# A change to a kernel

A Trainium2 kernel in Tile. Each change is traced through the code before it is run; then its result is given, and at the end why.

## The inputs

From the reference program:

~~~python
kernel_name = 'mk_cond_seq_d2_seqx_r2_d6ee20'
~~~

The reference program's inputs, by name, type and shape:

~~~text
x: float32 [4, 1024, 512]
cond_1024: float32 [4, 512]
mask_BxSxSx11_ik0: int32 [4, 1024, 1024, 11]
L0_cond_W_self: float32 [512, 1024]
L0_cond_b_self: float32 [512]
L0_cond_w_bias: float32 [11]
L0_cond_b_bias: float32 []
L0_cond_Wq: float32 [2, 512, 512]
L0_cond_bq: float32 [2, 512]
L0_cond_Wk: float32 [2, 512, 512]
L0_cond_bk: float32 [2, 512]
L0_cond_Wout: float32 [2, 16, 32, 512]
L0_cond_bout: float32 [2, 512]
L1_cond_W_mod: float32 [512, 3072]
L1_cond_b_mod: float32 [3072]
L1_cond_W_qkv: float32 [512, 3072]
L1_cond_W_out: float32 [1024, 512]
L1_cond_b_out: float32 [512]
L1_cond_W1: float32 [512, 2048]
L1_cond_b1: float32 [2048]
L1_cond_W2: float32 [2048, 512]
L1_cond_b2: float32 [512]
~~~

## The kernel

This version passes the check below. Parts that the changes do not touch are left out, as marked.

~~~python
from contextlib import ExitStack
import numpy as np
import concourse.bacc as bacc
import concourse.bass as bass
import concourse.tile as tile
from concourse import mybir
from concourse._compat import with_exitstack
from concourse.bass_utils import run_bass_kernel_spmd
from concourse.masks import make_identity
F32 = mybir.dt.float32
I32 = mybir.dt.int32
AF = mybir.ActivationFunctionType
ALU = mybir.AluOpType
AX = mybir.AxisListType
PSUM = bass.MemoryType.PSUM
P = 128
S = 1024
F = 512
FC = F // P
NT = S // P
GH, GD, NG, NL = 16, 32, 20, 11
GHC = P // GD
GCH = GH // GHC
NEG = 9000000000000000.0
H, D = 16, 64
INNER = H * D
MLP = 2048
MC = MLP // P
NGRP = 4
EPS = 1e-05
# ... lines 31 to 57 left out
):
    nc = tc.nc
    B = cond.shape[0]
    NTA = B * NT
    KV = B * NG
    def row(ap):
        return ap.unsqueeze(0)
    def evac(k, o, i):
        if k % 2 == 0:
            nc.scalar.copy(o, i)
        else:
            nc.vector.tensor_copy(o, i)
    cst = ctx.enter_context(tc.tile_pool(name="cst", bufs=1))
    ident = cst.tile([P, P], F32, name="ident")
    make_identity(nc, ident)
    eps = cst.tile([P, 1], F32, name="eps")
    nc.vector.memset(eps, EPS)
    def one_hot(k, b):
        return ident[32 * k : 32 * k + B, 32 * k + b : 32 * k + b + 1].to_broadcast([B, P])
    N_VEC = FC + 2 * FC + 2 * FC + MC + 6 * FC
    V_SELF, V_K, V_Q, V_1, V_MOD = 0, FC, 3 * FC, 5 * FC, 5 * FC + MC
    vecs = cst.tile([P, N_VEC], F32, name="vecs")
    modT = cst.tile([P, 4 * FC, B], F32, name="modT")
    SH_A, SC_A, SH_M, SC_M = 0, FC, 2 * FC, 3 * FC
    gates = cst.tile([P, F], F32, name="gates")
    mv1 = cst.tile([P, NTA, 2], F32, name="mv1")
    mv2 = cst.tile([P, NTA, 2], F32, name="mv2")
    rs1 = cst.tile([P, NTA], F32, name="rs1")
    rs2 = cst.tile([P, NTA], F32, name="rs2")
    def statistics(xt, mv, pool):
        st = pool.tile([P, 6], F32, name="st", tag="st", bufs=2)
        nc.vector.bn_stats(st, xt)
        nc.vector.bn_aggr(mv, st)
    def rstd(rs, mv, a, b):
        nc.scalar.activation(rs[:, a:b], mv[:, a:b, 1], AF.Sqrt, bias=eps)
        nc.vector.reciprocal(rs[:, a:b], rs[:, a:b])
    def spread(k, b, pg):
        nc.tensor.matmul(pg, lhsT=one_hot(k, b), rhs=gates[32 * k : 32 * k + B, :], start=True, stop=True)
        return pg
    x1d = [tc.dram_tile([P, F], F32, name=f"x1d{i}") for i in range(NTA)]
    x2d = [tc.dram_tile([P, F], F32, name=f"x2d{i}") for i in range(NTA)]
    with ExitStack() as gctx:
        KC0 = GH * 2 * NG // P
        HF = GH * NG
        gp = gctx.enter_context(tc.tile_pool(name="gp", bufs=1))
        kp = gp.tile([P, B, FC, 2 * HF], F32, name="kp")
        qbB = gp.tile([P, B, 2 * HF], F32, name="qbB")
        vb = gp.tile([P, B, KC0, P], F32, name="vb")
        qrB = gp.tile([P, B, F], F32, name="qrB")
        bsB = gp.tile([P, F], F32, name="bsB")
        wx = gp.tile([P, FC, F], F32, name="wx")
        scT = gp.tile([P, FC, 32], F32, name="scT")
        wb = gp.tile([P, NL], F32, name="wb")
        bb = gp.tile([P, 1], F32, name="bb")
        bmB = gp.tile([P, F], F32, name="bmB")
        boB = gp.tile([P, F], F32, name="boB")
        with ExitStack() as sctx:
            sp = sctx.enter_context(tc.tile_pool(name="sp", bufs=1))
            sps = sctx.enter_context(tc.tile_pool(name="sps", bufs=4, space=PSUM))
            mps = sctx.enter_context(tc.tile_pool(name="mps", bufs=2, space=PSUM))
            vcq = sp.tile([KV, 2 * F], F32, name="vcq")
            cnd = sp.tile([B, F], F32, name="cnd")
# ... lines 120 to 124 left out
            wq_in = sp.tile([P, FC, F], F32, name="wq_in")
            for t, src in ((wx, w_selfT[:F]), (wq_in, w_selfT[F:])):
                nc.sync.dma_start(t, src.rearrange("(c p) f -> p c f", p=P))
            rows = sp.tile([N_VEC, P], F32, name="rows")
# ... lines 129 to 137 left out
            for d in range(2):
                for src in (gwkT, gwq, gwoT):
                    t = sp.tile([P, FC, F], F32, name=f"w{d}", tag=f"w{len(ws)}")
                    nc.sync.dma_start(t, src[d].rearrange("(c p) f -> p c f", p=P))
                    ws.append(t)
            gboB = sp.tile([KV, 2, F], F32, name="gboB")
# ... lines 144 to 148 left out
            pv = sps.tile([P, F], F32, name="pv", tag="s")
            nc.tensor.transpose(pv[:, :N_VEC], rows, ident[:N_VEC, :N_VEC])
            nc.vector.tensor_copy(vecs, pv[:, :N_VEC])
            silu = sp.tile([B, F], F32, name="silu")
            nc.scalar.activation(silu, cnd, AF.Silu)
            condT = sp.tile([P, FC, B], F32, name="condT")
            nc.vector.memset(scT, 0.0)
            for t, src in ((condT, cnd), (scT[:, :, :B], silu)):
                pc = sps.tile([P, FC, B], F32, name="pc", tag="s")
# ... lines 158 to 160 left out
            pq = sps.tile([P, F], F32, name="pq", tag="s")
# ... lines 162 to 165 left out
            qrows = sp.tile([B, F], F32, name="qrows")
            nc.vector.tensor_copy(qrows, pq[:B])
            for b in range(B):
                pr = sps.tile([P, F], F32, name="pr", tag="s")
                nc.tensor.matmul(pr, lhsT=one_hot(0, b), rhs=qrows, start=True, stop=True)
                evac(b, qrB[:, b, :], pr)
            nz = sp.tile([KV, 1], F32, name="nz")
# ... lines 173 to 175 left out
            vcqT = sp.tile([P, 2 * FC, KV], F32, name="vcqT")
            for h in range(2):
                pt = sps.tile([P, FC, P], F32, name="pt", tag="s")
# ... lines 179 to 182 left out
            sfT = sp.tile([P, FC, KV], F32, name="sfT")
            for c in range(FC):
                pf = sps.tile([P, F], F32, name="pf", tag="s")
# ... lines 186 to 197 left out
            spr = sp.tile([KV, B, 2, GH, 2, NG], F32, name="spr")
# ... lines 199 to 205 left out
            own = sp.tile([P, KC0, GHC, GD], F32, name="own")
# ... lines 207 to 220 left out
            for d in range(2):
                wk, wq, wo = ws[3 * d : 3 * d + 3]
                pk = sps.tile([P, GCH, KV], F32, name="pk", tag="s")
# ... lines 224 to 232 left out
                po = sps.tile([P, F], F32, name="pvr", tag="s")
# ... lines 234 to 237 left out
                v = sp.tile([KV, F], F32, name="vrow", tag="vrow", bufs=2)
                nc.vector.tensor_tensor(v, po[:KV], gboB[:, d, :], ALU.add)
                vrow.append(v)
                kh = sp.tile([P, GCH, KV], F32, name="kh", tag="kh", bufs=2)
# ... lines 242 to 247 left out
                kbd = sp.tile([P, GCH, B, GHC, NG], F32, name="kbd", tag="kbd", bufs=2)
# ... lines 249 to 254 left out
                def placed(t, c):
                    return t.rearrange("p b (h d m) -> p b h d m", d=2, m=NG)[:, :, c * GHC : (c + 1) * GHC, d, :]
                for c in range(GCH):
                    flat = kbd[:, c].rearrange("p b h m -> p (b h m)")
                    for f in range(FC):
                        pw = sps.tile([P, B, GHC, NG], F32, name="pw", tag="s")
# ... lines 261 to 268 left out
                    pb = sps.tile([P, B, GHC, NG], F32, name="pb", tag="s")
# ... lines 270 to 277 left out
            for b in range(B):
                pv2 = mps.tile([P, KC0, P], F32, name="pv2", tag="m")
# ... lines 280 to 289 left out
        rp = ctx.enter_context(tc.tile_pool(name="rp", bufs=1, side="right", reuse_waits="tile"))
        qp = ctx.enter_context(tc.tile_pool(name="qp", bufs=1, side="right", reuse_waits="tile"))
        VB = 4
        xl, hT, wqk, wv, qT, kT, w1g, part = {}, {}, {}, {}, {}, {}, {}, {}
        NORM = ((x1d, mv1, rs1, SH_A, SC_A), (x2d, mv2, rs2, SH_M, SC_M))
        def norm_load(st, k):
            for i in range(k * VB, (k + 1) * VB):
                t = rp.tile([P, F], F32, name="xl", tag="xl", bufs=VB)
                nc.sync.dma_start(t, NORM[st][0][i])
                xl[st, i] = t
        def norm_row(st, i):
            _, mv, rs, _, _ = NORM[st]
            nc.vector.tensor_scalar(
                xl[st, i], xl[st, i], mv[:, i, 0:1], rs[:, i : i + 1], ALU.subtract, ALU.mult
            )
        def norm_rows(st, k):
            for i in range(k * VB, (k + 1) * VB):
                norm_row(st, i)
        def norm_T(st, k, c, bank, on_act=True):
# ... lines 309 to 312 left out
            elif c == 0:
                hT[st, k] = rp.tile([P, FC, VB * P], F32, name="hT", tag="hT", bufs=2)
# ... lines 315 to 324 left out
        def load_w(held, key, tag, src, cols):
            t = rp.tile([P, FC, 2, P], F32, name=tag, tag=tag, bufs=1 if tag == "wv" else 2)
            for k, col in enumerate(cols):
                nc.sync.dma_start(t[:, :, k, :], src[:, col : col + P].rearrange("(c p) f -> p c f", p=P))
            held[key] = t
        def load_qk(b, gp):
            load_w(wqk, (b, gp), "wqk", w_qkv, (gp * P, INNER + gp * P))
        def load_v(b, g):
            col = 2 * INNER + g * 2 * P
            load_w(wv, (b, g), "wv", w_qkv, (col, col + P))
        def load_w1(i, tag):
            load_w(w1g, i, tag, w1, (i * P, MLP // 2 + i * P))
        def mm_qk(b, gp, k, n, half, bank):
            held = (qT, kT)[k]
            if (b, gp) not in held:
                held[b, gp] = qp.tile([P, S], F32, name="qk"[k] + "T", tag="qk"[k] + "T", bufs=2)
# ... lines 341 to 357 left out
        HB = F // 2
        def sums_a(e, o, a11, a12, a21, a22):
            e.tensor_tensor(o[0], a21, a22, ALU.add)
            e.tensor_tensor(o[1], o[0], a11, ALU.subtract)
            e.tensor_tensor(a21, a11, a21, ALU.subtract)
            e.tensor_tensor(o[2], a12, o[1], ALU.subtract)
        def sums_b(e, o, b11, b12, b21, b22):
            e.tensor_tensor(o[0], b12, b11, ALU.subtract)
            e.tensor_tensor(o[1], b22, o[0], ALU.subtract)
            e.tensor_tensor(b12, b22, b12, ALU.subtract)
            e.tensor_tensor(o[2], b21, o[1], ALU.subtract)
        def seven(get, short, lhs, rhs, nk, room, done, nq=2, view=lambda t: t):
# ... lines 370 to 372 left out
            def product(t, which, fresh=False):
                for q in range(nq):
                    for k in range(nk):
                        nc.tensor.matmul(
                            t[:, q * width : (q + 1) * width],
                            lhsT=lhs(which, q, k),
                            rhs=rhs(which, q, k),
                            start=(fresh and q == 0 and k == 0),
                            stop=(k == nk - 1),
                            skip_group_check=True,
                        )
            def keep_c():
                s5.append(short())
                nc.scalar.copy(s5[0], c)
            def start_d():
                nc.vector.tensor_tensor(d, b, s5[0], ALU.add)
            def last():
                s6 = room()
                nc.vector.tensor_tensor(s6, view(b), view(s5[0]), ALU.add)
                done(1, 1, s6)
            return {
                "a": (lambda: product(a, 0, True), lambda: nc.scalar.copy(b, a)),
                "c": (lambda: product(c, 4, True), keep_c),
                "b": (lambda: product(b, 5), start_d),
                "a2": (lambda: product(a, 1), lambda: done(0, 0, a)),
                "b2": (lambda: product(b, 6), last),
                "d": (lambda: product(d, 2), lambda: done(0, 1, d)),
                "b3": (lambda: product(b, 3), lambda: done(1, 0, b)),
            }
        def with_four(**kw):
            parts = seven(**kw)
            def step(n):
                for f in parts[n]:
                    f()
            return [lambda n=n: step(n) for n in ("a", "c", "b", "a2", "b2", "d", "b3")]
        later = []
        def with_two(**kw):
            parts = seven(**kw)
            def step(names, order):
                for n in names:
                    parts[n][0]()
                later.extend(parts[n][1] for n in order)
            return [
                lambda names=names, order=order: step(names, order)
                for names, order in (("ca", "ca"), (("b", "a2"), ("a2", "b")), (("b2", "d"), ("b2", "d")), (("b3",), ("b3",)))
            ]
        ex, tx = {}, {}
        PIECE = {0: (0, 0), 1: (0, 1), 3: (1, 1), 6: (1, 0)}
        SUM_A, SUM_B = {4: 0, 5: 1, 2: 2}, {4: 0, 5: 1, 3: 2}
        def weight_sums(e, key, w, home):
            ex[key] = home()
            o = [ex[key][:, k * HB : (k + 1) * HB].rearrange("p (c f) -> p c f", c=2) for k in range(3)]
            sums_a(e, o, w[:, :2, 0, :], w[:, 2:, 0, :], w[:, :2, 1, :], w[:, 2:, 1, :])
        def of_weights(key, w, which, c):
            if which in SUM_A:
                at = SUM_A[which] * HB + c * P
                return ex[key][:, at : at + P]
            h, f = PIECE[which]
            return w[:, 2 * f + c, h, :]
        def row_sums(b):
            tx[b] = xp.tile([P, 6, F], F32, name="tx", tag="tx")
# ... lines 434 to 436 left out
            def one():
                nc.vector.tensor_tensor(o[0], b12, b11, ALU.subtract)
                nc.vector.tensor_tensor(o[1], b22, o[0], ALU.subtract)
            def two(k, e=nc.gpsimd):
                if k == 0:
                    e.tensor_tensor(b12, b22, b12, ALU.subtract)
                else:
                    e.tensor_tensor(o[2], b21, o[1], ALU.subtract)
            return one, two
        def of_rows(b, which, c):
            if which in SUM_B:
                return tx[b][:, 2 * SUM_B[which] + c, :]
            f, r = {0: (0, 0), 1: (1, 0), 2: (1, 1), 6: (0, 1)}[which]
            return hT[0, 2 * b + r][:, 2 * f + c, :]
        hs, hx = {}, {}
        def mlp_rows():
            h = hT[1, 0]
            if "mlp" not in tx:
                tx["mlp"] = xp.tile([P, 6, F], F32, name="tx", tag="tx")
            o = [tx["mlp"][:, k, :].rearrange("p (c r) -> p c r", c=2) for k in range(3)]
            sums_b(nc.gpsimd, o, h[:, :2, :HB], h[:, :2, HB:], h[:, 2:, :HB], h[:, 2:, HB:])
        def mlp_weights(e, i, home):
            weight_sums(e, i, w1g[i], home)
        def up_lhs(p):
            return lambda which, q, c: of_weights(2 * p + q, w1g[2 * p + q], which, c)
        def up_rhs(which, q, c):
            if which in SUM_B:
                return tx["mlp"][:, SUM_B[which], c * HB : (c + 1) * HB]
            f, r = {0: (0, 0), 1: (1, 0), 2: (1, 1), 6: (0, 1)}[which]
            return hT[1, 0][:, 2 * f + c, r * HB : (r + 1) * HB]
        def hidden(p, i, j):
            k = 2 * (2 * j + i)
            return hs[p][:, k : k + 2, :].rearrange("p q r -> p (q r)")
        def gelu(p, i, j, t):
            o = hidden(p, i, j)
            for q in (1, 0):
                m = i * MC // 2 + 2 * p + q
                cols = slice(q * HB, (q + 1) * HB)
                nc.scalar.activation(o[:, cols], t[:, cols], AF.Gelu, bias=vecs[:, V_1 + m : V_1 + m + 1])
        def up_sums(p):
            h = [hs[p][:, 2 * k : 2 * k + 2, :] for k in range(4)]
            sums_a(nc.vector, [hx[p][:, k] for k in range(3)], *h)
        ctx.enter_context(tc.manual_schedule())
        wp = gctx.enter_context(tc.tile_pool(name="wp", bufs=2, reuse_waits="tile"))
        ps = gctx.enter_context(tc.tile_pool(name="ps", bufs=1, space=PSUM))
        xs, adjs, xT, nzs, pfs, pas, sf, sfT2, msk, wts, att_t, softs = ({} for _ in range(12))
        def g_load(i):
            xs[i] = wp.tile([P, F], F32, name="xs", tag="xs", bufs=7)
            nc.sync.dma_start(xs[i], x[i * P : (i + 1) * P, :])
            adjs[i] = wp.tile([P, 2, NG * NL], I32, name="a", tag="a", bufs=2)
            for d in range(2):
                nc.sync.dma_start(adjs[i][:, d, :], adj[d, i * P : (i + 1) * P, :])
        def g_sum(i):
            nzs[i] = wp.tile([P, 1], F32, name="nz", tag="nz", bufs=4)
            junk = wp.tile([P, F], F32, name="junk", tag="junk", bufs=1)
            nc.scalar.activation(junk, xs[i], AF.Copy, accum_out=nzs[i])
        def opened(t):
            nc.tensor.matmul(t, lhsT=ident, rhs=wx[:, 0, : t.shape[-1]], start=True, stop=True)
        def g_start(i):
            pfs[i] = ps.tile([P, F], F32, name="pf", tag="pf", bufs=2)
            if i < 2:
                opened(pfs[i])
            nz = nzs.pop(i)
            nc.vector.tensor_scalar(nz, nz, 0.0, None, ALU.not_equal)
            nc.vector.scalar_tensor_tensor(pfs[i], qrB[:, i // NT, :], nz, bsB, ALU.mult, ALU.add)
        def g_startscores(i):
            pas[i] = ps.tile([P, 2, F], F32, name="pa", tag="pa")
            if i == 0:
                for n in range(2):
                    opened(pas[i][:, n, :])
            nc.scalar.copy(pas[i][:, :, :HF], qbB[:, i // NT, :].rearrange("p (n k) -> p n k", n=2))
        def g_xT(i):
            pt = ps.tile([P, FC, P], F32, name="pt", tag="tr")
            for c in range(FC):
                nc.tensor.transpose(pt[:, c, :], xs[i][:, c * P : (c + 1) * P], ident)
            xT[i] = wp.tile([P, FC, P], F32, name="xT", tag="xT")
            nc.scalar.copy(xT[i], pt)
        def g_self(i):
            for c in range(FC):
                nc.tensor.matmul(
                    pfs[i], lhsT=xT[i][:, c, :], rhs=wx[:, c, :], start=False, stop=(c == FC - 1),
                    skip_group_check=True,
                )
            del xT[i]
        def g_selfout(i):
            sf[i] = wp.tile([P, F], F32, name="sf", tag="sf", bufs=4)
            nc.scalar.copy(sf[i], pfs.pop(i))
        def g_selfT(i):
            pt = ps.tile([P, FC, P], F32, name="pt2", tag="tr")
            for c in range(FC):
                nc.tensor.transpose(pt[:, c, :], sf[i][:, c * P : (c + 1) * P], ident)
            sfT2[i] = wp.tile([P, FC, P], F32, name="sfT2", tag="sfT2", bufs=1)
            nc.scalar.copy(sfT2[i], pt)
        def g_mask1(i):
            af = wp.tile([P, 2 * NG, NL], F32, name="af", tag="af", bufs=1)
            nc.gpsimd.tensor_copy(af.rearrange("p m l -> p (m l)"), adjs.pop(i).rearrange("p d k -> p (d k)"))
            ab = wp.tile([P, 2 * NG, NL], F32, name="ab", tag="ab", bufs=1)
            nc.gpsimd.tensor_tensor(ab, af, wb.unsqueeze(1).to_broadcast([P, 2 * NG, NL]), ALU.mult)
            msk[i] = af, ab
        def g_mask2(i):
            af, ab = msk[i]
            on, add, mul = (wp.tile([P, 2 * NG], F32, name=n, tag=n) for n in ("on", "add", "mul"))
            nc.vector.tensor_reduce(on, af, axis=AX.X, op=ALU.add)
            nc.vector.tensor_reduce(add, ab, axis=AX.X, op=ALU.add)
            nc.vector.tensor_scalar(mul, on, 0.0, float(1.0 / np.sqrt(GD)), ALU.is_gt, ALU.mult)
            nc.vector.tensor_scalar(on, on, 0.0, -NEG, ALU.is_le, ALU.mult)
            nc.vector.scalar_tensor_tensor(add, add, bb, on, ALU.add, ALU.add)
            msk[i] = mul, add
# ... lines 545 to 557 left out
        def g_soft1(i):
            t = wp.tile([P, GH, 2 * NG], F32, name="t", tag="t", bufs=1)
            half = [P, 2, GH // 2, 2 * NG]
            nc.vector.tensor_tensor(
                t.rearrange("p (n h) k -> p n h k", n=2),
                pas.pop(i)[:, :, :HF].rearrange("p n (h k) -> p n h k", k=2 * NG),
                msk[i][0].unsqueeze(1).unsqueeze(1).to_broadcast(half),
                ALU.mult,
            )
            softs[i] = t
        def g_soft2(i):
            t = softs[i]
            nc.gpsimd.tensor_tensor(t, t, msk.pop(i)[1].unsqueeze(1).to_broadcast([P, GH, 2 * NG]), ALU.add)
        flat = [P, 2 * GH, NG]
        def g_soft3(i):
            mx = wp.tile([P, 2 * GH], F32, name="mx", tag="mx")
            tm = softs[i].rearrange("p h (d m) -> p (h d) m", d=2)
            nc.vector.tensor_reduce(mx, tm, axis=AX.X, op=ALU.max)
            nc.vector.tensor_tensor(tm, tm, mx.unsqueeze(2).to_broadcast(flat), ALU.subtract)
        def g_soft4(i):
            nc.scalar.activation(softs[i], softs[i], AF.Exp)
        def g_soft5(i):
            sm = wp.tile([P, 2 * GH], F32, name="sm2", tag="sm2")
            tm = softs.pop(i).rearrange("p h (d m) -> p (h d) m", d=2)
            nc.vector.tensor_reduce(sm, tm, axis=AX.X, op=ALU.add)
            nc.vector.reciprocal(sm, sm)
            wts[i] = wp.tile([P, 2 * GH, NG], F32, name="wts", tag="wts", bufs=1)
            nc.gpsimd.tensor_tensor(wts[i], tm, sm.unsqueeze(2).to_broadcast(flat), ALU.mult)
        def g_weightsT(i):
            att_t[i] = wp.tile([P, KC0, P], F32, name="wT", tag="wT", bufs=1)
            w = wts.pop(i).rearrange("p h m -> p (h m)")
            pt = ps.tile([P, KC0, P], F32, name="pt3", tag="wt")
            for k in range(KC0):
                nc.tensor.transpose(pt[:, k, :], w[:, k * P : (k + 1) * P], ident)
            nc.scalar.copy(att_t[i], pt)
        pos = {}
        def g_startattend(i):
            pos[i] = ps.tile([P, F], F32, name="po", tag="po")
            if i == 0:
                opened(pos[i])
            nc.scalar.copy(pos[i], sf.pop(i))
        def g_attend(i):
            for k in range(KC0):
                at = k * 3 * GD
                nc.tensor.matmul(
                    pos[i][:, at : at + P],
                    lhsT=att_t[i][:, k, :],
                    rhs=vb[:, i // NT, k, :],
                    start=False,
                    stop=(k == KC0 - 1),
                    skip_group_check=True,
                )
            del att_t[i]
        def g_rows(i):
            nc.vector.scalar_tensor_tensor(xs[i], pos.pop(i), 0.0, xs[i], ALU.max, ALU.add)
            nc.sync.dma_start(x1d[i], xs[i])
        mods = {}
        CW = F // 2
        def g_modload(r):
            kind, half = divmod(r, 2)
            if r == 2:
                for k, (at, bias) in enumerate(((2 * F, b_out), (5 * F, b2))):
                    nc.sync.dma_start(bmB[64 * k : 64 * (k + 1)], row(b_mod[at : at + F]).broadcast_to([64, F]))
                    nc.sync.dma_start(boB[64 * k + 32 : 64 * k + 64], row(bias).broadcast_to([32, F]))
            mods[r] = wp.tile([P, FC, 4, CW], F32, name="wm", tag="wm", bufs=1)
            for k, blk in enumerate(((0, 1, 3, 4), (2, 5))[kind]):
                at = blk * F + half * CW
                nc.sync.dma_start(mods[r][:, :, k, :], w_mod[:, at : at + CW].rearrange("(c p) f -> p c f", p=P))
        def g_mod(r):
            kind, half = divmod(r, 2)
            pm = ps.tile([P, F], F32, name="pm", tag="tr")
# ... lines 629 to 644 left out
            mrow = wp.tile([P, F], F32, name="mrow", tag="junk", bufs=1)
            nc.scalar.copy(mrow[:, :CW], pm[:, :CW])
            pt = ps.tile([P, 2, 4, 32], F32, name="ptm", tag="tr")
# ... lines 648 to 657 left out
        def do(f, i):
            if 0 <= i < NTA:
                f(i)
        def bank_l0(name):
            return ps.tile([P, F], F32, name=name, tag="tr")
        def bank_pf(name):
            return ps.tile([P, F], F32, name=name, tag="pf", bufs=2)
        todo = [(0, 0, k, n, half, bank_pf) for k in range(2) for n in range(2) for half in range(2)]
        def ahead(n):
            for _ in range(n):
                mm_qk(*todo.pop(0))
# ... lines 669 to 716 left out
    xp = ctx.enter_context(tc.tile_pool(name="xp", bufs=1, side="right", reuse_waits="tile"))
    vp = ctx.enter_context(tc.tile_pool(name="vp", bufs=1, side="right", reuse_waits="tile"))
    octx = ctx.enter_context(ExitStack())
    op_ = octx.enter_context(tc.tile_pool(name="op", bufs=1, side="right", reuse_waits="tile"))
    pctx = ctx.enter_context(ExitStack())
    ps = pctx.enter_context(tc.tile_pool(name="ps2", bufs=1, space=PSUM))
    with ExitStack() as actx:
        ap_ = actx.enter_context(tc.tile_pool(name="ap", bufs=1, reuse_waits="tile"))
        MM = dict(tag="mm", bufs=2)
        q1, q2 = (ps.tile([P, F], F32, name=n, tag=n) for n in ("q1", "q2"))
        two_banks = {"ma": q2, "mb": q1, "mc": q1, "md": q2}
        NP = 2 * NGRP
        GW = 2 * P
        U = 32
        KC = S // P
        QB = 256
        QT = QB // P
        NB = S // QB
        wout, gate = {}, {}
        vt, oT, xr, wn, wd, wT = {}, {}, {}, {}, {}, {}
        def bank(name):
            return ps.tile([P, F], F32, name=name, **MM)
        def load_out(b, g):
            t = op_.tile([P, 2, F], F32, name="wout", tag="wout", bufs=2)
            nc.sync.dma_start(t, w_out[g * GW : (g + 1) * GW, :].rearrange("(c p) f -> p c f", p=P))
            wout[b, g] = t
        def gate_out(b, g):
            t = wout[b, g]
            for p in range(2):
                nc.gpsimd.tensor_tensor(t[:, p, :], t[:, p, :], gate[b][0], ALU.mult)
        def load_rows(b, n):
            t = op_.tile([P, F], F32, name="xr", tag="xr", bufs=NT)
            nc.sync.dma_start(t, x1d[b * NT + n])
            xr[b, n] = t
        def gate_rows(b, n):
            nc.gpsimd.tensor_tensor(xr[b, n], xr[b, n], gate[b][1], ALU.add)
        def gates_of(b):
            got = []
            for k in range(2):
                t = op_.tile([P, F], F32, name=f"gate{k}", tag=f"gate{k}")
                nc.scalar.copy(t, spread(k, b, bank("pg")))
                got.append(t)
            gate[b] = got
        def short():
            return op_.tile([P, F], F32, name="s", tag="s", bufs=2)
        def home_ex():
            return xp.tile([P, 3 * HB], F32, name="ex", tag="ex", bufs=2)
        def qk_sums(b, gp):
            weight_sums(nc.gpsimd, ("qk", b, gp), wqk[b, gp], home_ex)
        def v_sums(b, g):
            weight_sums(nc.gpsimd, ("v", b, g), wv[b, g], home_ex)
        def keys_of(t):
            return t.rearrange("p (m k c) -> p m k c", c=4, k=32)
        def keys_at(b, gp, j):
            return kT[b, gp].rearrange("p (c m k) -> p m k c", c=4, m=NT)[:, 4 * j : 4 * j + 4]
        def qk_steps(b, gp):
            def room():
                return keys_at(b, gp, 1)
            def done(i, j, t):
                for k, held in enumerate((qT, kT)):
                    if (b, gp) not in held:
                        held[b, gp] = qp.tile([P, S], F32, name="qk"[k] + "T", tag="qk"[k] + "T", bufs=2)
                if i == 0:
                    nc.scalar.mul(qT[b, gp][:, j * F : (j + 1) * F], t, float(D**-0.5))
                elif j == 0:
                    nc.scalar.copy(keys_at(b, gp, 0), keys_of(t))
# ... lines 783 to 787 left out
        def v_steps(b, g):
            def at(i, j):
                if (b, g) not in vt:
                    vt[b, g] = vp.tile([P, NT, GW], F32, name="v", tag="v", bufs=2)
                return vt[b, g][:, VB * j : VB * (j + 1), i * P : (i + 1) * P]
            def rows_of(t):
                return t.rearrange("p (n f) -> p n f", n=VB)
            def done(i, j, t):
                if (i, j) != (1, 1):
                    nc.scalar.copy(at(i, j), rows_of(t))
# ... lines 798 to 802 left out
        def attend(b, gp, k):
            po = ps.tile([P, QB], F32, name="pav", **MM)
# ... lines 805 to 815 left out
            if k == 0:
                oT[b, gp] = op_.tile([P, S], F32, name="oT", tag="oT", bufs=3)
# ... lines 818 to 821 left out
        def project(b, g, n):
            po = ps.tile([P, F], F32, name="pout", **MM)
# ... lines 824 to 837 left out
        def scores(b, gp, t):
            sc = [ps.tile([P, S], F32, name="psc", tag="sc", bufs=2) for _ in range(2)]
# ... lines 840 to 850 left out
        def largest(sc):
            mx = ap_.tile([P, 1], F32, name="mx", tag="mx", bufs=4)
            nc.vector.tensor_reduce(mx, sc, axis=AX.X, op=ALU.max, negate=True)
            return mx
        def weights(sc, mx):
            w = ap_.tile([P, S], F32, name="w", tag="w", bufs=4)
            sm = ap_.tile([P, 1], F32, name="sm", tag="sm", bufs=4)
            nc.scalar.activation(w, sc, AF.Exp, bias=mx, accum_out=sm)
            return w, sm
        def scaled(j, w, sm):
            nc.vector.reciprocal(sm, sm)
            if j == 0:
                nc.scalar.mul(w, w, sm)
            else:
                nc.gpsimd.tensor_scalar(w, w, sm, None, ALU.mult)
        def turn(b, gp, t, j):
            k, at = divmod(t, QT)
            if at == 0:
                wd[j] = ap_.tile([P, 4 * KC, QT, U], F32, name="wd", tag=f"wd{j}", bufs=1 + j)
                if j == 0:
                    wT[b, gp, k] = ap_.tile([P, 2, 4, KC, QT * U], F32, name="wT", tag="wT", bufs=2)
            nc.vector.transpose(wd[j][:, :, at, :], wn.pop((b, gp, t, j)).rearrange("p (m k) -> p m k", k=U))
            if at == QT - 1:
                flat = wd[j].rearrange("p m t q -> p (m t q)")
                for u in range(4):
                    nc.sync.dma_start(
                        wT[b, gp, k][:, j, u].rearrange("p m q -> p (m q)"), flat[U * u : U * (u + 1), :]
                    )
        def home_q(tag):
            return lambda: qp.tile([P, S], F32, name="ex", tag=tag, bufs=2)
        def home_v():
            return vp.tile([P, NT, GW], F32, name="hs", tag="v", bufs=2)
        def halves():
            two = [ps.tile([P, S], F32, name="up", tag="sc", bufs=2) for _ in range(2)]
            return {n: two[k // 2][:, k % 2 * F : (k % 2 + 1) * F] for k, n in enumerate(("ma", "mb", "mc", "md"))}
        fill = []
        NS = B * NP * NT
        LAG = 4
        chain = []
        def add(lo, hi, units, place, f, *args):
            fill.append((lo, hi, units, place, lambda: f(*args)))
        def add_steps(lo, hi, units, steps):
            for k, f in enumerate(steps):
                chain.append(len(fill))
                add(lo + k, hi + k, units * (1 if k == 3 else 2), 2, f)
        ORDER = (
            ("qk", 0, -5, -5, -11, -8), ("v", 0, -1, 0, -12, -6), ("qk", 1, 2, 3, -5, -2),
            ("qk", 2, 8, 11, 2, 5), ("v", 1, 9, 16, 4, 6), ("qk", 3, 16, 19, 10, 13),
            ("qk", 4, 24, 27, 18, 21), ("v", 2, 25, 31, 20, 22), ("qk", 5, 32, 35, 26, 29),
            ("qk", 6, 40, 43, 34, 37), ("v", 3, 40, 47, 35, 38), ("qk", 7, 48, 48, 42, 45),
        )
        for b in range(B):
            s0 = b * NP * NT
            for kind, n, lo, hi, ld, sm in ORDER:
                if b == 0 and lo < 8:
                    if (kind, n) == ("qk", 0):
                        continue
                    lo, hi, sm = (0, 0, -1) if kind == "v" else (4, 4, 1)
                units, load, sums, steps = (
                    (1, load_qk, qk_sums, qk_steps) if kind == "qk" else (1.05, load_v, v_sums, v_steps)
                )
                if b > 0 or lo >= 8:
                    add(s0 + ld, s0 + ld, 0, 0, load, b, n)
                add(s0 + sm, s0 + sm, 0, 4, sums, b, n)
                add_steps(s0 + lo, s0 + hi, units, steps(b, n))
            for gp in range(NP):
                g, p = divmod(gp, 2)
                at = s0 + gp * NT
                if gp == 0 and b > 0:
                    for h, (ld, rws, tr) in enumerate(
                        ((-16, (-15, -14, -14, -13), -12), (-10, (-9, -9, -8, -8), -7))
                    ):
                        add(at + ld, at + ld, 0, 0, norm_load, 0, 2 * b + h)
                        for n, rw in enumerate(rws):
                            add(at + rw, at + rw, 0, 4, norm_row, 0, (2 * b + h) * VB + n)
# ... lines 926 to 931 left out
                for k in range(NB):
                    lo = at + QT * k + LAG
                    add(lo, lo + (lo < NS - 8), 2, 1, attend, b, gp, k)
                if p == 1:
                    for n in range(NT):
                        lo = at + QT * (NB - 1) + LAG + (3 if g == 0 else 2)
                        add(lo, lo + 7, 1, 2, project, b, g, n)
                if gp == 0:
                    lo = max(at - 3, 0)
                    add(lo, lo, 0.5, 2, gates_of, b)
                    for n in range(NT):
                        lo = at + (1 + n if b == 0 else 13 + n // 2)
                        add(lo, lo, 0, 0, load_rows, b, n)
                        add(lo + 1, lo + 1, 0, 4, gate_rows, b, n)
                if p == 0:
                    add(at + 8, at + 8, 0, 0, load_out, b, g)
                    add(at + 9, at + 9, 0, 4, gate_out, b, g)
        add(3, 3, 0, 4, rstd, rs1, mv1, NT, NTA)
        add(NS - 20, NS - 20, 0, 4, rstd, rs2, mv2, 0, 3 * NT)
        add(NS - 16, NS - 16, 0, 0, norm_load, 1, 0)
        for n in range(VB):
            add(NS - 15 + n, NS - 15 + n, 0, 4, norm_row, 1, n)
        for c in range(FC):
            add(NS - 11 + c // 2, NS - 11 + c // 2, 0.4, 3, norm_T, 1, 0, c, bank)
        def put_w1(i, t):
            w1g[i] = t
            for k in range(2):
                col = k * MLP // 2 + i * P
                nc.sync.dma_start(t[:, :, k, :], w1[:, col : col + P].rearrange("(c p) f -> p c f", p=P))
        def put_w1_rows():
            t = rp.tile([P, FC, VB * P], F32, name="w1h", tag="hT", bufs=2)
            for k in range(2):
                put_w1(3 + k, t[:, :, k * HB : (k + 1) * HB].rearrange("p c (k f) -> p c k f", k=2))
        for i in range(3):
            add(NS - 12 + i, NS - 12 + i, 0, 0, load_w1, i, "wqk" if i < 2 else "wv")
        add(NS - 7, NS - 7, 0, 0, put_w1_rows)
        add(NS - 8, NS - 8, 0, 4, mlp_rows)
        for i in range(4):
            at = NS - (10, 9, 6, 5)[i]
            add(at, at, 0, 4, mlp_weights, nc.gpsimd, i, home_ex if i < 2 else home_q("qk"[i - 2] + "T"))
        def room0():
            hs[0] = hs.get(0) or home_v()
            return hidden(0, 1, 1)
        def done0(i, j, t):
            hs[0] = hs.get(0) or home_v()
            if (i, j) != (1, 1):
                nc.scalar.copy(hidden(0, i, j), t)
# ... lines 979 to 982 left out
        where = [f[0] for f in fill]
        inside = set(chain)
        def load_of(ks):
            used = {}
            for k in ks:
                used[where[k]] = used.get(where[k], 0) + fill[k][2]
            return used
        def order_chain():
            used = load_of(k for k in range(len(fill)) if k not in inside)
            best = {0: (0, ())}
            for s in range(-8, NS):
                new = {}
                for n, (cost, at) in best.items():
                    load = used.get(s, 0)
                    for m in range(2):
                        if m > 0:
                            if n + m > len(chain) or not fill[chain[n + m - 1]][0] <= s <= fill[chain[n + m - 1]][1]:
                                break
                            load += fill[chain[n + m - 1]][2]
                        if n + m < len(chain) and fill[chain[n + m]][1] <= s:
                            continue
                        c = cost + load * load
                        if n + m not in new or c < new[n + m][0]:
                            new[n + m] = c, (at, (s,) * m)
                best = new
            at = best[len(chain)][1]
            slots = []
            while at:
                at, part_ = at
                slots.append(part_)
            for k, s in zip(chain, [s for part_ in reversed(slots) for s in part_]):
                where[k] = s
        def order_others():
            used = load_of(range(len(fill)))
            moved = True
            while moved:
                moved = False
                for k, (lo, hi, units, _, _) in enumerate(fill):
                    if k in inside:
                        continue
                    to = min(range(lo, hi + 1), key=lambda s: used.get(s, 0) - (units if s == where[k] else 0))
                    if used.get(to, 0) + units < used[where[k]] - 1e-9:
                        used[where[k]] -= units
                        used[to] = used.get(to, 0) + units
                        where[k] = to
                        moved = True
        for _ in range(4):
            order_chain()
            order_others()
        kinds = {}
        for k, f in enumerate(fill):
            if k not in inside:
                kinds.setdefault((f[0], f[1], f[2], f[3]), []).append(k)
        for ks in kinds.values():
            for k, w in zip(ks, sorted(where[k] for k in ks)):
                where[k] = w
        def emit(a, b):
            for s in range(a, b):
                for _, k in sorted((f[3], k) for k, f in enumerate(fill) if where[k] == s):
                    fill[k][4]()
        first_sums, more_sums = row_sums(0)
# ... lines 1044 to 1047 left out
        before = None
        for s in range(NS + 1):
# ... lines 1050 to 1064 left out
            if s < NS:
# ... lines 1066 to 1068 left out
                before = now
            if s < NS:
                emit(s, s + 1)
        sc_banks = halves()
        late = []
        second = with_four(
            get=sc_banks.get, short=short, lhs=up_lhs(1), rhs=up_rhs, nk=2, room=short,
            done=lambda i, j, t: late.append((i, j, t)),
        )
        for k in (0, 3):
            second[k]()
        for i in (5, 6):
            t = home_q("qk"[i - 5] + "T")()
            put_w1(i, t.rearrange("p (c k f) -> p c k f", c=FC, k=2))
        for i in range(2):
            for j in range(2):
                gelu(0, i, j, hidden(0, i, j))
        emit(NS, NS + 2)
        for k in (1, 2, 4, 5, 6):
            second[k]()
        emit(NS + 2, NS + 4)
        hs[1] = home_v()
        for i, j, t in late:
            gelu(1, i, j, t)
    with ExitStack() as mctx:
        mp = mctx.enter_context(tc.tile_pool(name="mp", bufs=1, reuse_waits="tile"))
        hs[2] = mp.tile([P, NT, HB], F32, name="hs2")
        hs[3] = mp.tile([P, NT, HB], F32, name="hs3")
        put_w1(7, mp.tile([P, FC, 2, P], F32, name="w1_7"))
        for i in range(4, MC // 2):
            mlp_weights(nc.vector, i, lambda: mp.tile([P, 3 * HB], F32, name="ex", tag="ex", bufs=4))
        emit(NS + 4, NS + 24)
        octx.close()
        pctx.close()
        mp2 = mctx.enter_context(tc.tile_pool(name="mp2", bufs=1, reuse_waits="tile"))
        ps = mctx.enter_context(tc.tile_pool(name="ps3", bufs=1, space=PSUM))
        w2s = [mp2.tile([P, 4, F], F32, name=f"w2_{k}") for k in range(4)]
        for k in (0, 2, 1, 3):
            nc.sync.dma_start(w2s[k], w2[k * F : (k + 1) * F, :].rearrange("(c p) f -> p c f", p=P))
        w2x = [mp2.tile([P, 3, 4, HB], F32, name=f"w2x{k}") for k in range(2)]
        for p in range(4):
            hx[p] = mp2.tile([P, 3, 2, HB], F32, name=f"hx{p}")
        up_banks, dn_banks = (
            {n: ps.tile([P, F], F32, name=n + x) for n in ("ma", "mb", "mc", "md")} for x in "ud"
# ... lines 1113 to 1116 left out
        gate2, bias2 = (tx["mlp"][:, k, :] for k in (3, 4))
        def dn_lhs(which, t, c):
            p, q = divmod(c, 2)
            rows = slice(t * P, (t + 1) * P)
            at = {4: 0, 5: 1, 2: 2}.get(which)
            if at is not None:
                return hx[p][:, at, q, rows]
            return hs[p][:, 2 * {0: 0, 1: 1, 6: 2, 3: 3}[which] + q, rows]
        def dn_rhs(which, t, c):
            k, r = divmod(c, 4)
            at = {4: 0, 5: 1, 3: 2}.get(which)
            if at is not None:
                return w2x[k][:, at, r, :]
            h, f = {0: (0, 0), 1: (1, 0), 2: (1, 1), 6: (0, 1)}[which]
            return w2s[2 * h + k][:, r, f * HB : (f + 1) * HB]
        def new_bank(name):
            flip.append(0)
            return up_banks[("ma", "mc")[len(flip) % 2]]
        def short():
            return mp2.tile([P, F], F32, name="s", tag="s", bufs=3)
        flip = []
        rows2 = {}
        NB2 = NTA // VB
        for k in range(NB2):
            b = k * VB // NT
            nxt = k + 1
            if nxt < NB2:
# ... lines 1144 to 1161 left out
            def between():
# ... lines 1163 to 1170 left out
                for n in range(VB):
                    i = k * VB + n
                    rows2[n] = rp.tile([P, F], F32, name="x2", tag="xl", bufs=VB)
# ... lines 1174 to 1176 left out
                for n in range(VB):
                    nc.gpsimd.tensor_tensor(rows2[n], rows2[n], bias2, ALU.add)
            def dn_done(i, j, t):
                y = t if (i, j) == (1, 1) else short()
                g = gate2[:, j * HB : (j + 1) * HB].unsqueeze(1).to_broadcast([P, 2, HB])
                nc.vector.tensor_tensor(
                    y.rearrange("p (t f) -> p t f", t=2), t.rearrange("p (t f) -> p t f", t=2), g, ALU.mult
                )
                for n in range(2):
                    o = rows2[2 * i + n][:, j * HB : (j + 1) * HB]
                    nc.vector.tensor_tensor(o, o, y[:, n * HB : (n + 1) * HB], ALU.add)
                    if (i, j) in ((0, 1), (1, 0)):
                        at = k * VB + 2 * i + n
                        nc.sync.dma_start(out[at * P : (at + 1) * P, :], rows2[2 * i + n])
            steps = with_four(
                get=dn_banks.get, short=short, lhs=dn_lhs, rhs=dn_rhs, nk=MC // 2, room=short, done=dn_done
# ... lines 1193 to 1203 left out
):
# ... lines 1205 to 1234 left out
    for name, a in ins.items():
        a = np.ascontiguousarray(a)
        arrays[f"in_{name}"] = a
        args.append(nc.dram_tensor(f"in_{name}", a.shape, mybir.dt.from_np(a.dtype), kind="ExternalInput").ap())
    args.append(nc.dram_tensor("out_0", (nb * s, f), F32, kind="ExternalOutput").ap())
# ... lines 1240 to 1244 left out
~~~

## The check

Each version is built for the chip and then run in the instruction-level simulator with its race detector on. The run must end, and the outputs must be finite and agree with the reference within bounds. A version can fail by a data race, a semaphore race, a deadlock, NaN or inf, wrong values, a read of memory that it has not written, or a refusal by the build. The simulator fills memory that was never written with NaN and refuses most reads of bytes that still belong to an earlier tile. Tile gives a tile its slot at its first write; tiles of one tag take their slots in the order in which the code first writes them, while other ready work may be reordered; a deadlock over slots is found when the kernel is built.

## Change 1, to the kernel above

~~~diff
--- before.py
+++ after.py
@@ -737,7 +737,7 @@
         def bank(name):
             return ps.tile([P, F], F32, name=name, **MM)
         def load_out(b, g):
-            t = op_.tile([P, 2, F], F32, name="wout", tag="wout", bufs=2)
+            t = op_.tile([P, 2, F], F32, name="wout", tag="wout", bufs=1)
             nc.sync.dma_start(t, w_out[g * GW : (g + 1) * GW, :].rearrange("(c p) f -> p c f", p=P))
             wout[b, g] = t
         def gate_out(b, g):
@@ -758,9 +758,9 @@
                 got.append(t)
             gate[b] = got
         def short():
-            return op_.tile([P, F], F32, name="s", tag="s", bufs=2)
+            return op_.tile([P, F], F32, name="s", tag="s", bufs=1)
         def home_ex():
-            return xp.tile([P, 3 * HB], F32, name="ex", tag="ex", bufs=2)
+            return xp.tile([P, 3 * HB], F32, name="ex", tag="ex", bufs=1)
         def qk_sums(b, gp):
             weight_sums(nc.gpsimd, ("qk", b, gp), wqk[b, gp], home_ex)
         def v_sums(b, g):
@@ -866,7 +866,7 @@
         def turn(b, gp, t, j):
             k, at = divmod(t, QT)
             if at == 0:
-                wd[j] = ap_.tile([P, 4 * KC, QT, U], F32, name="wd", tag=f"wd{j}", bufs=1 + j)
+                wd[j] = ap_.tile([P, 4 * KC, QT, U], F32, name="wd", tag=f"wd{j}", bufs=2)
                 if j == 0:
                     wT[b, gp, k] = ap_.tile([P, 2, 4, KC, QT * U], F32, name="wT", tag="wT", bufs=2)
             nc.vector.transpose(wd[j][:, :, at, :], wn.pop((b, gp, t, j)).rearrange("p (m k) -> p m k", k=U))
@@ -894,25 +894,32 @@
                 chain.append(len(fill))
                 add(lo + k, hi + k, units * (1 if k == 3 else 2), 2, f)
         ORDER = (
-            ("qk", 0, -5, -5, -11, -8), ("v", 0, -1, 0, -12, -6), ("qk", 1, 2, 3, -5, -2),
-            ("qk", 2, 8, 11, 2, 5), ("v", 1, 9, 16, 4, 6), ("qk", 3, 16, 19, 10, 13),
-            ("qk", 4, 24, 27, 18, 21), ("v", 2, 25, 31, 20, 22), ("qk", 5, 32, 35, 26, 29),
-            ("qk", 6, 40, 43, 34, 37), ("v", 3, 40, 47, 35, 38), ("qk", 7, 48, 48, 42, 45),
+            ("qk", 0, -5, -5), ("v", 0, -1, 0), ("qk", 1, 2, 3), ("qk", 2, 8, 11), ("v", 1, 9, 16), ("qk", 3, 16, 19),
+            ("qk", 4, 24, 27), ("v", 2, 25, 31), ("qk", 5, 32, 35), ("qk", 6, 40, 43), ("v", 3, 40, 47), ("qk", 7, 48, 48),
         )
+        ends = {"qk": [None, None], "v": []}
+        behind = []
         for b in range(B):
             s0 = b * NP * NT
-            for kind, n, lo, hi, ld, sm in ORDER:
+            for kind, n, lo, hi in ORDER:
                 if b == 0 and lo < 8:
                     if (kind, n) == ("qk", 0):
+                        ends[kind] = ends[kind][1:]
                         continue
-                    lo, hi, sm = (0, 0, -1) if kind == "v" else (4, 4, 1)
+                    lo, hi = (0, 0) if kind == "v" else (4, 4)
                 units, load, sums, steps = (
                     (1, load_qk, qk_sums, qk_steps) if kind == "qk" else (1.05, load_v, v_sums, v_steps)
                 )
                 if b > 0 or lo >= 8:
-                    add(s0 + ld, s0 + ld, 0, 0, load, b, n)
-                add(s0 + sm, s0 + sm, 0, 4, sums, b, n)
+                    old = ends[kind].pop(0)
+                    if old is not None:
+                        behind.append((len(fill), old, 1))
+                    add(-1, -1, 0, 0, load, b, n)
+                if chain:
+                    behind.append((len(fill), chain[-2], 0))
+                add(-1, -1, 0, 4, sums, b, n)
                 add_steps(s0 + lo, s0 + hi, units, steps(b, n))
+                ends[kind].append(chain[-1])
             for gp in range(NP):
                 g, p = divmod(gp, 2)
                 at = s0 + gp * NT
@@ -944,8 +951,8 @@
                         add(lo, lo, 0, 0, load_rows, b, n)
                         add(lo + 1, lo + 1, 0, 4, gate_rows, b, n)
                 if p == 0:
-                    add(at + 8, at + 8, 0, 0, load_out, b, g)
-                    add(at + 9, at + 9, 0, 4, gate_out, b, g)
+                    add(at + 16, at + 16, 0, 0, load_out, b, g)
+                    add(at + 17, at + 17, 0, 4, gate_out, b, g)
         add(3, 3, 0, 4, rstd, rs1, mv1, NT, NTA)
         add(NS - 20, NS - 20, 0, 4, rstd, rs2, mv2, 0, 3 * NT)
         add(NS - 16, NS - 16, 0, 0, norm_load, 1, 0)
@@ -966,9 +973,9 @@
             add(NS - 12 + i, NS - 12 + i, 0, 0, load_w1, i, "wqk" if i < 2 else "wv")
         add(NS - 7, NS - 7, 0, 0, put_w1_rows)
         add(NS - 8, NS - 8, 0, 4, mlp_rows)
-        for i in range(4):
-            at = NS - (10, 9, 6, 5)[i]
-            add(at, at, 0, 4, mlp_weights, nc.gpsimd, i, home_ex if i < 2 else home_q("qk"[i - 2] + "T"))
+        for i in range(3):
+            at = NS - (10, 9, 6)[i]
+            add(at, at, 0, 4, mlp_weights, nc.gpsimd, i, home_q("qk"[i - 1] + "T") if i > 0 else home_ex)
         def room0():
             hs[0] = hs.get(0) or home_v()
             return hidden(0, 1, 1)
@@ -1029,9 +1036,11 @@
         for _ in range(4):
             order_chain()
             order_others()
+        for k, n, late in behind:
+            where[k] = where[n] + late
         kinds = {}
         for k, f in enumerate(fill):
-            if k not in inside:
+            if k not in inside and k not in {k for k, _, _ in behind}:
                 kinds.setdefault((f[0], f[1], f[2], f[3]), []).append(k)
         for ks in kinds.values():
             for k, w in zip(ks, sorted(where[k] for k in ks)):
@@ -1072,14 +1081,14 @@
         sc_banks = halves()
         late = []
         second = with_four(
-            get=sc_banks.get, short=short, lhs=up_lhs(1), rhs=up_rhs, nk=2, room=short,
+            get=sc_banks.get, short=short, lhs=up_lhs(1), rhs=up_rhs, nk=2,
+            room=lambda: rp.tile([P, F], F32, name="s6", tag="xl", bufs=VB),
             done=lambda i, j, t: late.append((i, j, t)),
         )
         for k in (0, 3):
             second[k]()
-        for i in (5, 6):
-            t = home_q("qk"[i - 5] + "T")()
-            put_w1(i, t.rearrange("p (c k f) -> p c k f", c=FC, k=2))
+        put_w1(5, home_q("qT")().rearrange("p (c k f) -> p c k f", c=FC, k=2))
+        mlp_weights(nc.vector, 3, home_q("kT"))
         for i in range(2):
             for j in range(2):
                 gelu(0, i, j, hidden(0, i, j))
@@ -1094,7 +1103,8 @@
         mp = mctx.enter_context(tc.tile_pool(name="mp", bufs=1, reuse_waits="tile"))
         hs[2] = mp.tile([P, NT, HB], F32, name="hs2")
         hs[3] = mp.tile([P, NT, HB], F32, name="hs3")
-        put_w1(7, mp.tile([P, FC, 2, P], F32, name="w1_7"))
+        for i in (6, 7):
+            put_w1(i, mp.tile([P, FC, 2, P], F32, name=f"w1_{i}"))
         for i in range(4, MC // 2):
             mlp_weights(nc.vector, i, lambda: mp.tile([P, 3 * HB], F32, name="ex", tag="ex", bufs=4))
         emit(NS + 4, NS + 24)
@@ -1133,7 +1143,7 @@
             flip.append(0)
             return up_banks[("ma", "mc")[len(flip) % 2]]
         def short():
-            return mp2.tile([P, F], F32, name="s", tag="s", bufs=3)
+            return mp2.tile([P, F], F32, name="s", tag="s", bufs=2)
         flip = []
         rows2 = {}
         NB2 = NTA // VB
~~~

### Trace

1. The diff in order.
 - `wout` goes from 2 slots to 1 (pool `op_`).
 - `short` tag "s" goes 2 to 1. `home_ex` tag "ex" goes 2 to 1 (pool `xp`).
 - `wd0` goes 1 to 2 slots.
 - `ORDER` loses its load and sum positions. `ends` and `behind` derive them from the chain.
 - `load_out`/`gate_out` move from `at + 8`/`at + 9` to `at + 16`/`at + 17`.
 - `mlp_weights` is scheduled for i = 0..2, with i = 1, 2 in tags qT and kT.
 - `behind` is applied to `where` and excluded from `kinds`.
 - The second up product takes its `room` from `rp` tag "xl". w1 block 5 goes to qT, and the sums of block 3 to kT on VectorE.
 - w1 blocks 6 and 7 go to `mp`.
 - The down-phase `short` goes 3 to 2.

2. Space. `wd0` has 4*8*2*32 = 2048 fp32, so it adds 8 KiB. Savings in that phase are `wout` 4 KiB, "s" 2 KiB and "ex" 3 KiB, 9 KiB together. Later `mp` gains 4 KiB, with 2 KiB less for `s` in `mp2` and 3 KiB less for "ex" in `xp`. No phase grows.

3. Can the sums of the next product claim the only "ex" slot before its last reader is issued? The readers are products 4, 5 and 2 (`SUM_A`). `with_two` runs them as "ca", ("b","a2"), ("b2","d"), then "b3". Product 2 is in the third step, which is `chain[-2]` when the next sums are added. The sums have place 4 and the step place 2 in that slot, so the reader is emitted first. "b3" is product 3, which `PIECE` serves from raw weights. The "ex" rotation closes.

4. Weight loads. For b = 0, `ends["qk"]` becomes `[None]`, then `[None, qk1]`. qk2 pops None and loads at -1. qk3 pops qk1 and loads one slot after its last step. v1 pops v0's last step, which fits a one-slot "wv". v0's steps are at 0, 1, 2, 3, so v1 loads at 4. Each load precedes its sums. Whether every reader of the first `wqk` tile was emitted before slot -1 rests on lines left out around `todo`.

5. Up product sums. Block 1 goes to qT at NS-9. Head pair 6 of the last batch occupies slots NS-16 to NS-9, and `emit(s, s + 1)` closes the iteration. The body of that loop and `scores` are partly left out, so the exact last reader cannot be confirmed, but the position is consistent. Block 3's sums come after `second[0]` and `second[3]`, whose products 0 and 1 read `w[:, :2, 0]` and `w[:, 2:, 0]`. `sums_a` changes only `w[:, :2, 1]` in place, so these reads are unharmed. `second[1]`, the first reader of `ex[3]`, is later. The s6 tile in "xl" is [P, F], and the four earlier "xl" tiles had their normalised rows transposed from NS-11 on.

6. The "s" tag in the down phase. s5 is live until `last` writes s6. The `done(0, 0, a)` tile is taken and finished between the two. With 2 slots, s6 needs the slot of that finished tile while s5 still holds the other. Slots come from a free pool, so this has a free slot once the (0, 0) tile's reads finish. Strict rotation would be a problem; the printed lines do not settle the builder's choice, so nothing is concluded.

7. `wout` with one slot. Take g with even pair start E. Load is at E+16 and gate at E+17. Projection starts at E+8+6+4+2 = E+20 (E+21 for g = 0) and its last slot is at most E+28. The next load is at E+32, so one slot suffices. For the last group E = NS-16: load NS, gate NS+1, both in `emit(NS, NS + 2)`, with projection from NS+4. The wout tile itself closes.

8. What else does the moved `gate_out` read? `nc.gpsimd.tensor_tensor(t[:, p, :], t[:, p, :], gate[b][0], ALU.mult)`. `gate[b][0]` is `op_.tile([P, F], F32, name=f"gate{k}", tag=f"gate{k}")`, in a pool with `bufs=1` and no override. So each batch's gate tile takes the same single slot. `gates_of` is added at `lo = max(at - 3, 0)`, with lo equal to hi, so the slot search cannot move it.

9. Numbers, with NP = 8, NT = 8, so 64 slots per batch. Batch 0: `gates_of` at 0. Its `gate_out` calls for g = 0, 1, 2, 3 start from at = 0, 16, 32, 48. Before the change they were at 9, 25, 41, 57; now they are at 17, 33, 49, 65. Batch 1 has at = 64, so `gates_of(1)` is at 61. Before, the last reader of batch 0's gate (57) came before 61. Now `gate_out(0, 3)` at 65 comes after it.

10. Is there a second batch? `rstd, rs1, mv1, NT, NTA` and `rstd, rs2, mv2, 0, 3 * NT` presuppose more than one, as `NTA = B * NT`. The collision recurs at each batch boundary.

11. Could it resolve itself? `nc.scalar.copy(t, spread(k, b, bank("pg")))` at slot 61 is the first write of the new `gate0` and needs the old tile's release. That release needs `gate_out(0, 3)`, a Pool instruction emitted at 65. The body runs under `tc.manual_schedule()`, so the copy stands earlier in the order. The Exp activations of `weights` emitted after the copy stand behind it in that order. GpSimd's queue has `scaled` for j = 1, which needs those Exp results, ahead of `gate_out(0, 3)`. The ring is: ACT copy waits on Pool `gate_out`, Pool waits on its earlier `scaled`, and `scaled` waits on ACT Exp behind the copy. `gate[0]` still names the old tile in Python, so no alias replaces the dependency.

12. Other readers of the gate tiles: `gate_rows` reads `gate[b][1]` at 2 to 9 for b = 0, and for later batches at 14 + n // 2 past the start, well before the next `gates_of`. Only `gate0` is caught.

13. Weighing. The ex, weight and wout rotations close; the down-phase `s` is open but comes later. The gate tile of batch 1 claims a one-slot tag four emission slots before batch 0's last reader, on every placement. The forecast is a slot deadlock, found when the kernel is built.

Verdict before the run: it deadlocks (chance of passing: 5 in 100).

### Result

The version deadlocked.

~~~text
DeadlockException: Deadlock detected!
Tile gate0_6544 (needed by I-6547, InstTensorCopy from kernel.py::757) is waiting for a slot of tag 'gate0' (without tag= or offset=, a tile's tag is its name) of pool 'op' (bufs=1); all of that tag's slots are held by gate0_3599.
Tile pav_6589 (needed by I-6590, InstMatmult from kernel.py::809) is waiting for a slot of tag 'mm' of pool 'ps2' (bufs=2); all of that tag's slots are held by pg_6545, pg_6549.
If the tiles on a line above must be live at the same time, raise bufs= for their tag or give some of them another tag.
  line 1250, in kernel: with tile.TileContext(nc) as tc:
~~~

## Trying a fix

Steps 8 to 11 found this fault: `gate0_6544`, written by the copy I-6547, waits for `gate0_3599`, whose reader `gate_out(0, 3)` stands at 65 behind `gates_of(1)` at 61. The waiting `pav_6589` behind `pg_6545` and `pg_6549` is its consequence. Moving `gates_of` needs no space.

~~~diff
--- before.py
+++ after.py
@@ -945,5 +945,5 @@
                         add(lo, lo + 7, 1, 2, project, b, g, n)
                 if gp == 0:
-                    lo = max(at - 3, 0)
+                    lo = at + (4 if b > 0 else 0)
                     add(lo, lo, 0.5, 2, gates_of, b)
                     for n in range(NT):
~~~

`gates_of(1)` moves to 68, after `gate_out(0, 3)` at 65 and before its own readers: `gate_rows` from 78 and `gate_out(1, 0)` at 81. Batch 0 stays at 0. No tile grows. The half unit at 68 may shift the slot search, but within its printed bounds. The remaining risks are a rotation on left-out lines and the two-slot "s" of the down phase, whose third tile needs a free-pool slot; both seem likely to hold. Chance of passing: 83 in 100.

The patched version passed the check.

The pass confirms that batch 1's gates can be written at 68, and that the two-slot "s" of the down phase closes. The patch cures the fault with no added wait or tile; the patched version was not run on a chip. It gives up the early place of `gates_of`, three slots before the batch, and keeps all of the change. A second slot for `gate0` alone would also break the wait, for 2 KiB more; that was not run.

## Why change 1 failed

Under `tc.manual_schedule()`, every reader of the old tile of a `bufs=1` tag must be able to run without the first write of the new tile and without the work held behind that write. Placing the readers ahead of that write in the code's order ensures this as long as nothing they wait for, a slot of another tag included, is held behind that write; a later reader whose way leads through the held work closes a ring. The rule comes from the one slot in the code and from the check's account of slots. Before the change, batch 0's last `gate_out` stood at 57, ahead of `gates_of(1)` at 61, and that order alone protected the slot.

On a chip. The build stops while the instructions are being ordered, so no program exists and nothing reaches a chip.

The trace in hindsight. The forecast was right. Steps 8 and 9 decided it, and both recount. Step 11's ring through `scaled` and Exp is not what the message prints; it names the `mm` banks held by two `pg` tiles, which the step left out. Steps 4 and 5 leaned on left-out lines. Step 6's doubt about "s" is answered by the patched version, which keeps two slots and `room=short` there and passes. The pass also supports the `wout`, "ex", "xl" and weight-load placements, in that version's order.

To carry over. When a change moves a scheduled reader later, list every tile it reads, including ones the diff never names, and compare its last slot in one batch with the slot where the next batch first writes the same `bufs=1` tag.
